# A change to a kernel

A Trainium2 kernel in Tile. Each change is traced through the code before it is run; then its result is given, and at the end why.

## The kernel

This version passes the check below. Parts that the changes do not touch are left out, as marked.

~~~python
from contextlib import ExitStack
import concourse.bass as bass
import concourse.tile as tile
from concourse import bass_isa, mybir
from concourse._compat import with_exitstack
from concourse.masks import make_identity
F32 = mybir.dt.float32
BF16 = mybir.dt.bfloat16
I32 = mybir.dt.int32
U32 = mybir.dt.uint32
AF = mybir.ActivationFunctionType
ALU = mybir.AluOpType
AX = mybir.AxisListType
PSUM = bass.MemoryType.PSUM
DRAM = bass.MemoryType.DRAM
P = 128
LN_EPS = 1e-5
Q_EPS = 1e-8
MAGIC = 12582912.0
MASKED = -(2.0**62) * 1.359375
@with_exitstack
def tile_kernel(ctx: ExitStack, tc: tile.TileContext, io: dict, out: bass.AP):
    nc = tc.nc
    x_d, ctx_d, mask_d = io["x"], io["ctx_1024"], io["mask_Bx1xSxS2_ik1"]
    B, S, D = x_d.shape
    H, HD = 16, 16
    DC = D // P
    QT = S // P
    NT = B * QT
    F = io["L0_ffn_w1"].shape[0]
    FC = F // P
    NE = io["L1_ffn_Wr"].shape[1]
    TB = 4
    NB = NT // TB
    BPB = TB // QT
    TOPK = 6
    scale = 1.0 / float(D) ** 0.5
    big = ctx.enter_context(tc.tile_pool(name="big", bufs=1))
    const = ctx.enter_context(tc.tile_pool(name="const", bufs=1))
    small = ctx.enter_context(tc.tile_pool(name="small", bufs=4))
    until_moe = ctx.enter_context(ExitStack())
    early = until_moe.enter_context(tc.tile_pool(name="early", bufs=1, side="right"))
    kx = until_moe.enter_context(tc.tile_pool(name="kx", bufs=3, side="right"))
    dram = ctx.enter_context(tc.tile_pool(name="dram", bufs=1, space=DRAM))
    x = big.tile([P, NT, D], F32, tag="x", name="x")
    warm = const.tile([P, 1], F32, name="warm")
    def load_x(b0, b1):
        for b in range(b0, min(b1, B)):
            nc.sync.dma_start(
                x[:, b * QT : (b + 1) * QT, :], x_d[b].rearrange("(t p) d -> p t d", p=P)
            )
    load_x(0, 1)
    ident = const.tile([P, P], F32, name="ident")
    make_identity(nc, ident)
    ones16 = const.tile([P, P], BF16, name="ones16")
    nc.vector.memset(ones16, 1.0)
    ident16 = const.tile([P, P], BF16, name="ident16")
    nc.scalar.copy(ident16, ident)
    ones = const.tile([P, P], F32, name="ones")
    nc.vector.memset(ones, 1.0)
    ST = 256
    HT = ST // 2
    NPAIR = 2 * NT * P
    NF = -(-(NPAIR - NE * (ST - 1)) // ST)
    NH = (NPAIR + NE * (HT - 1)) // HT - 2 * NF
    MT = NF + NH
    tile_at = [2 * j if j < NF else NF + j for j in range(MT)]
    NCLR = -(-(2 * NF + NH) // 2)
    woutT = early.tile([P, DC, D], F32, name="woutT")
    w1T = early.tile([P, DC, F], BF16, name="w1T")
    w2T = early.tile([P, FC, D], BF16, name="w2T")
    sw1 = early.tile([P, FC], F32, name="sw1")
    def ln_stats(mv, t):
        st = small.tile([P, 6], F32, tag="bn", name=f"bn_{t}")
        nc.vector.bn_stats(st, x[:, t, :])
        nc.vector.bn_aggr(mv[:, t, :], st)
    def ln_rstd(rstd, mv, t0, n, who, by=1.0):
        ve = small.tile([P, n], F32, tag="ve", name=f"ve_{who}_{t0}")
        nc.vector.tensor_scalar(ve, mv[:, t0 : t0 + n, 1], LN_EPS, None, ALU.add)
        first = small.tile([P, n], I32, tag="r0", name=f"r0_{who}_{t0}")
        nc.vector.tensor_scalar(first, ve.bitcast(I32), -0.5, float(0x5F3759DF), ALU.mult, ALU.add)
        y = first.bitcast(F32)
        for i in range(3):
            last = i == 2
            k = by if last else 1.0
            u = small.tile([P, n], F32, tag="r1", name=f"r1_{who}_{t0}_{i}")
            nc.vector.tensor_mul(u, y, y)
            nc.vector.scalar_tensor_tensor(u, u, -0.5 * k, ve, ALU.mult, ALU.mult)
            z = rstd[:, t0 : t0 + n] if last else y
            nc.vector.scalar_tensor_tensor(z, u, 1.5 * k, y, ALU.add, ALU.mult)
    def ln_apply(dst, mv, rstd, t):
        nc.vector.tensor_scalar(
            dst, x[:, t, :], mv[:, t, 0:1], rstd[:, t : t + 1], ALU.subtract, ALU.mult
        )
    def new_stats(who):
        mv = const.tile([P, NT, 2], F32, tag="mv_" + who, name="mv_" + who)
        rstd = const.tile([P, NT], F32, tag="rstd_" + who, name="rstd_" + who)
        return mv, rstd
    mv0, rstd0 = new_stats("0")
    mv1, rstd1 = new_stats("1")
    mv2, rstd2 = new_stats("2")
    mv3, rstd3 = new_stats("3")
    rmax1 = early.tile([P, NT], F32, name="rmax1")
    wkq = early.tile([P, DC, D], F32, name="wkq")
    wvo = early.tile([P, DC, D], F32, name="wvo")
    bkq = early.tile([P, DC], F32, name="bkq")
    kbq = early.tile([P, DC], F32, name="kbq")
    bvo3 = early.tile([P, D], BF16, name="bvo3")
    csum = early.tile([P, DC, B], F32, name="csum")
    with tc.tile_pool(name="pa", bufs=2) as pa, tc.tile_pool(
        name="ps_w", bufs=3, space=PSUM
    ) as ps_w, tc.tile_pool(name="ps_o", bufs=1, space=PSUM) as ps_o, tc.tile_pool(
        name="ps_m", bufs=1, space=PSUM
    ) as ps_m, tc.manual_schedule(engines={mybir.EngineType.PE}):
        def mtile(shape, name, dtype=F32):
            return ps_m.tile(shape, dtype, tag="m", name=name)
        def columns():
            bt = mtile([P, n_rows], "bt")
            nc.tensor.transpose(bt, brows, ident[:n_rows, :n_rows])
            nc.scalar.copy(bcol, bt)
            yield
        def prep_wout():
            wraw = pa.tile([P, DC, D], F32, tag="wout", bufs=1, name="wout_raw")
            nc.gpsimd.dma_start(wraw, io["L0_xattn_W_out"].rearrange("(c p) d -> p c d", p=P))
            yield
            for ec in range(DC):
                tp = mtile([P, DC, P], f"wo_t{ec}")
                for dc in range(DC):
                    nc.tensor.transpose(tp[:, dc, :], wraw[:, ec, dc * P : (dc + 1) * P], ident)
                nc.scalar.copy(woutT[:, :, ec * P : (ec + 1) * P], tp)
                yield
        integers = {}
        def quant_weight(w_d, s, who):
            n_out, n_in = w_d.shape
            oc_n = n_out // P
            step = max(512 // n_in, 1)
            w = pa.tile([P, oc_n, n_in], F32, tag="wraw", bufs=1, name="w_" + who)
            nc.gpsimd.dma_start(w, w_d.rearrange("(c p) d -> p c d", p=P))
            yield
            for c in range(0, oc_n, step):
                nc.vector.tensor_reduce(
                    s[:, c : c + step],
                    w[:, c : c + step, :],
                    axis=AX.X,
                    op=ALU.max,
                    apply_absolute_value=True,
                )
                yield
            nc.vector.tensor_scalar(s, s, Q_EPS, 1.0 / 127.0, ALU.max, ALU.mult)
            r = small.tile([P, oc_n], F32, tag="wr" + who, bufs=1, name="r_" + who)
            nc.vector.reciprocal(r, s)
            for c in range(0, oc_n, step):
                for i in range(c, c + step):
                    nc.vector.tensor_scalar(
                        w[:, i, :], w[:, i, :], r[:, i : i + 1], MAGIC, ALU.mult, ALU.add
# ... lines 156 to 159 left out
                yield
            while who == "w2" and "w1_turned" not in integers:
                yield
            q = pa.tile([P, oc_n, n_in], BF16, tag="wq", bufs=1, name="q_" + who)
# ... lines 164 to 171 left out
        def turn_weight(wT, who):
            while who not in integers:
                yield
            q = integers[who]
# ... lines 176 to 188 left out
        sw2 = early.tile([P, DC], F32, name="sw2")
        def turned(w, wT, who):
            for ec in range(DC):
                tp = mtile([P, DC, P], f"{who}_t{ec}")
                for c in range(DC):
                    nc.tensor.transpose(tp[:, c, :], w[:, c, ec * P : (ec + 1) * P], ident)
                nc.scalar.copy(wT[:, ec, :], tp.rearrange("p c q -> p (c q)"))
                yield
        def product(dst, aT, b_):
# ... lines 198 to 208 left out
            yield
        def by_vector(dst, aT, at):
            pw = mtile([P, DC], dst.name + "_p")
            for c in range(DC):
                for ec in range(DC):
                    nc.tensor.matmul(
                        pw[:, c : c + 1],
                        aT[:, ec, c * P : (c + 1) * P],
                        bcol[:, at + ec : at + ec + 1],
                        start=(ec == 0),
                        stop=(ec == DC - 1),
# ... lines 220 to 222 left out
        def pair_weights():
            wT = [
                pa.tile([P, DC, D], F32, tag="turned", bufs=2, name=f"turned{i}") for i in range(2)
# ... lines 226 to 231 left out
            wvT = pa.tile([P, DC, D], F32, tag="turned", bufs=2, name="turned2")
            bvb = pa.tile([P, DC, P], F32, tag="dg", bufs=1, name="bvb")
# ... lines 234 to 243 left out
            left = pa.tile([P, D], F32, tag="bvo", bufs=1, name="bvo")
            nc.vector.tensor_tensor(left, pw, bo_row, ALU.add)
            nc.vector.memset(bvo3, 0.0)
            for i in range(3):
                part = pa.tile([P, D], BF16, tag="bvo_part", bufs=1, name=f"bvo_part{i}")
# ... lines 249 to 253 left out
        def background():
            yield from prep_wout()
            yield from columns()
            yield from pair_weights()
            yield from turn_weight(w1T, "w1")
            yield from turn_weight(w2T, "w2")
        def integer_weights():
            yield from quant_weight(io["L0_ffn_w1"], sw1, "w1")
            yield from quant_weight(io["L0_ffn_w2"], sw2, "w2")
        def stats0(b0, b1):
            t0, t1 = b0 * QT, b1 * QT
            for t in range(t0, t1):
                ln_stats(mv0, t)
            ln_rstd(rstd0, mv0, t0, t1 - t0, "0", scale)
        def stats_ahead():
            yield
            yield
            for b0, b1 in [(3, 4)] + [(b, b + 2) for b in range(4, B, 2)]:
                for b in range(b0, b1):
                    for t in range(b * QT, (b + 1) * QT):
                        ln_stats(mv0, t)
                    yield
                ln_rstd(rstd0, mv0, b0 * QT, (b1 - b0) * QT, "0", scale)
                yield
                for _ in range(0 if b0 == 3 else 5):
                    yield
        G = H // 4
        HP = 32
        cxps = [pa.tile([P, QT, H, HP], F32, tag=f"cxp{i}", bufs=1, name=f"cxp{i}") for i in range(4)]
        qps = [pa.tile([P, QT, H, HP], F32, tag=f"qp{i}", bufs=1, name=f"qp{i}") for i in range(2)]
        def clear_context(t_, eng):
            eng.memset(t_, 0.0)
            for g in range(G):
                eng.memset(t_[:, :, 4 * g : 4 * g + 4, HD + g : HD + g + 1], 1.0)
            eng.memset(t_[:, :, :, HD + G : HD + G + 1], 1.0)
# ... lines 289 to 291 left out
        mxcs = [pa.tile([P, QT, 4, HP], F32, tag=f"mxc{i}", bufs=1, name=f"mxc{i}") for i in range(2)]
# ... lines 293 to 305 left out
        def clear_slots(j0, j1, after):
            with tc.issue_after(after):
                for j in range(j0, min(j1, NCLR)):
                    nc.gpsimd.dma_start(
                        xs_d[j * ST : (j + 1) * ST, :].rearrange("(t p) d -> p t d", p=P), zero
                    )
        seqs, fetched = {}, {}
        order = {}
        def behind():
            return tc.issue_after(order["last"])
        def fetch(b):
            cx = pa.tile([P, QT, D], F32, tag="cx", bufs=2, name=f"cx{b}")
            nc.sync.dma_start(cx, ctx_d[b].rearrange("(t p) d -> p t d", p=P))
            mi = pa.tile([P, QT, S], I32, tag="mi", name=f"mi{b}")
            nc.sync.dma_start(mi, mask_d[b, 0].rearrange("(t p) k -> p t k", p=P))
            fetched[b] = cx, mi
        def prep(b):
            if b not in fetched:
                fetch(b)
            cx, mi = fetched.pop(b)
# ... lines 326 to 335 left out
            mb = pa.tile([P, QT, S], BF16, tag="mb", bufs=3, name=f"mb{b}")
# ... lines 337 to 346 left out
            if b == 0:
                order["last"] = last.ins
            with behind():
                nc.vector.tensor_scalar(mb, mi, 0.0, MASKED, ALU.is_equal, ALU.mult)
            if b > 1 and b + 2 < B:
                fetch(b + 2)
            kT = pa.tile([P, G, S], F32, tag="kT", bufs=3, name=f"kT{b}")
            qT = pa.tile([P, G, S], F32, tag="qT", bufs=3, name=f"qT{b}")
            mbT = pa.tile([P, QT, S], BF16, tag="mbT", bufs=3, name=f"mbT{b}")
            mx = small.tile([P, QT, H], F32, tag="mx", name=f"mx{b}")
# ... lines 357 to 379 left out
        def largest(b, r):
            pr = seqs[b]
            qt, gp = divmod(r, 2)
            sps = [ps_w.tile([P, 2, 2, S], F32, tag="w", name=f"sp{b}_{r}_{j}") for j in range(2)]
# ... lines 384 to 393 left out
            for j in range(4):
                for g in range(2):
                    h = 4 * (2 * gp + g) + j
                    junk = pa.tile([P, S], BF16, tag="junk", name=f"junk{b}_{r}_{h}")
                    order["last"] = nc.vector.tensor_tensor_reduce(
                        out=junk,
                        in0=sps[j // 2][:, j % 2, g, :],
# ... lines 401 to 407 left out
        def shift(b):
            pr = seqs[b]
            mxc = mxcs[b % 2]
            if b < 2:
                nc.gpsimd.memset(mxc, 0.0)
            with tc.high_priority():
                nc.vector.tensor_scalar(
                    mxc[:, :, :, HD : HD + G],
# ... lines 416 to 421 left out
            for t in range(QT):
                nc.tensor.transpose(
                    tp[:, t, :], mxc[:, t].rearrange("p j c -> p (j c)"), ident
                )
            with tc.high_priority():
                for gs in (slice(0, 1), slice(1, G)) if b == 0 else (slice(0, G),):
                    to = pr["qT"][:, gs, :]
# ... lines 429 to 434 left out
            if b == 0:
                order["last"] = done
            yield
        def weights(b, g, pTs):
            pr = seqs[b]
            tps = [ps_w.tile([P, 2, QT, S], F32, tag="w", name=f"st{b}_{g}_{i}") for i in range(2)]
# ... lines 441 to 461 left out
            for i in range(2):
                pT = pa.tile([P, 2, QT, S], F32, tag="pT", bufs=4, name=f"pT{b}_{g}_{i}")
# ... lines 464 to 466 left out
        def values(b, g, pTs):
            pr = seqs[b]
            if g == 0:
                pr["oT"] = pa.tile([P, G, S], F32, tag="oT", name=f"oT{b}")
            if g % 2 == 0:
                pr["o"] = ps_o.tile([P, 2, S], F32, tag="o", name=f"o{b}_{g}")
# ... lines 473 to 484 left out
        def finish(b):
            pr = seqs.pop(b)
            o = pa.tile([P, QT, H, HD], F32, tag="o", name=f"on{b}")
            for t in range(QT):
# ... lines 489 to 495 left out
                ri = small.tile([P, H], F32, tag="ri", name=f"ri{b}_{t}")
                with tc.high_priority():
                    nc.vector.reciprocal(ri, tp[:, :, HD + G])
                    nc.vector.tensor_tensor(
# ... lines 500 to 513 left out
            onT = pa.tile([P, DC, QT, P], F32, tag="onT", name=f"onT{b}")
# ... lines 515 to 523 left out
            for t in range(QT):
                nc.gpsimd.tensor_tensor(xb[:, t, :], xb[:, t, :], bout_row, ALU.add)
            with tc.high_priority():
                nc.vector.tensor_tensor(xb, pp, xb, ALU.add)
            yield
        def summary(b):
            for t in range(QT):
                ln_stats(mv1, b * QT + t)
                yield
            nc.vector.tensor_reduce(
                rmax1[:, b * QT : (b + 1) * QT],
                x[:, b * QT : (b + 1) * QT, :],
                axis=AX.X,
                op=ALU.max,
            )
            yield
        def piece(gen):
            if gen is not None:
                next(gen, None)
        nc.scalar.activation(warm, ones[:, 0:1], AF.Exp)
# ... lines 544 to 550 left out
        piece(first_prep)
        with behind():
            stats0(1, 2)
        first_prep = prep(1)
# ... lines 555 to 572 left out
        brows = early.tile([n_rows, P], F32, name="brows")
        at, cols = 0, []
        for v_d, n in vecs:
            nc.sync.dma_start(brows[at : at + n, :], v_d.rearrange("(r q) -> r q", q=P))
            cols.append(at)
            at += n
        bcol = const.tile([P, n_rows], F32, name="bcol")
        C_B1, C_B2, C_BQ, C_BK, C_BV, C_BFS = cols
        def row_bcast(name):
            t = early.tile([P, D], F32, name="row_" + name)
            nc.sync.dma_start(t, io[name].partition_broadcast(P))
            return t
        bout_row = row_bcast("L0_xattn_b_out")
        bo_row = row_bcast("L1_xattn_bo")
        def load_w(name, eng):
            t = early.tile([P, DC, D], F32, name="w_" + name)
            eng.dma_start(t, io[name].rearrange("(c p) e -> p c e", p=P))
            return t
# ... lines 591 to 594 left out
        wr = early.tile([P, DC, NE], F32, name="wr")
        nc.gpsimd.dma_start(wr, io["L1_ffn_Wr"].rearrange("(c p) e -> p c e", p=P))
        bps_row = const.tile([P, D], F32, name="bps_row")
        nc.gpsimd.dma_start(bps_row, io["L1_ffn_bproj_s"].partition_broadcast(P))
        zsel = early.tile([P, 2 * B - 1], F32, name="zsel")
        nc.vector.memset(zsel, 0.0)
        nc.vector.memset(zsel[:, B - 1 : B], 1.0 / D)
        avg = early.tile([B, B], F32, name="avg")
        nc.vector.memset(avg, 1.0 / B)
        iota_l = early.tile([B, S], F32, name="iota_l")
# ... lines 605 to 607 left out
        iota_j = const.tile([P, MT], F32, name="iota_j")
        nc.gpsimd.iota(
            iota_j[:, :NF],
            pattern=[[2, NF]],
            base=0,
            channel_multiplier=0,
            allow_small_or_imprecise_dtypes=True,
        )
        nc.gpsimd.iota(
            iota_j[:, NF:],
            pattern=[[1, NH]],
            base=2 * NF,
            channel_multiplier=0,
            allow_small_or_imprecise_dtypes=True,
        )
        before = const.tile([P, P], F32, name="before")
# ... lines 624 to 627 left out
        XW = D + 2
        xs_d = dram.tile([NCLR * ST, XW], F32, name="xs_d")
        ys_d = dram.tile([2 * (NT * P + ST), D], F32, name="ys_d")
        iota_e = const.tile([P, NE], F32, name="iota_e")
# ... lines 632 to 634 left out
        iota_p = const.tile([NE, 1], F32, name="iota_p")
# ... lines 636 to 638 left out
        bfc8 = const.tile([NE, F], F32, name="bfc8")
        nc.gpsimd.dma_start(bfc8, io["L1_ffn_bfc"])
        zero = early.tile([P, ST // P, XW], F32, name="zero")
# ... lines 642 to 654 left out
        for _ in shift(0):
            pass
        with behind():
            stats0(2, 3)
        load_x(5, 9)
        pend = None
        for b in range(B + 1):
            nxt = prep(b + 2) if b + 2 < B else rest
# ... lines 663 to 669 left out
            for r in range(4):
# ... lines 671 to 676 left out
                piece(jobs[r][0])
                if pend is not None:
                    values(*pend)
                piece(jobs[r][1])
                pend = (b, r, []) if b < B else None
                wts = weights(*pend) if b < B else None
                piece(wts)
                piece(jobs[r][2])
# ... lines 685 to 687 left out
                for m in later:
                    largest(*divmod(m, 4))
                with behind():
                    piece(ahead)
                    if r < 3:
# ... lines 693 to 701 left out
    def all_max(dst, src, who):
        nc.gpsimd.partition_all_reduce(dst, src, P, bass_isa.ReduceOp.max)
    sc = ctx.enter_context(tc.tile_pool(name="sc", bufs=1))
    gp = until_moe.enter_context(tc.tile_pool(name="gp", bufs=1, side="right"))
    cTs = [
        (kx if b < 4 else gp).tile([P, QT * XW], F32, tag=f"cT{b}", bufs=1, name=f"cT{b}")[:, : DC * S].rearrange(
# ... lines 708 to 712 left out
    gq = until_keys.enter_context(tc.tile_pool(name="gq", bufs=1, side="right"))
    gT = gq.tile([P, B, DC, S], F32, name="gT")
    with tc.tile_pool(name="pb", bufs=2) as pb, tc.tile_pool(
        name="ps_h", bufs=2, space=PSUM
    ) as ps_h, tc.tile_pool(name="ps_b", bufs=2, space=PSUM) as ps_b, tc.tile_pool(
        name="ps_y", bufs=2, space=PSUM
    ) as ps_y:
        ln_rstd(rstd1, mv1, 0, NT, "1")
        g0 = sc.tile([P, NT], F32, name="g0")
        nc.vector.tensor_tensor(g0, rmax1, mv1[:, :, 0], ALU.subtract)
        nc.vector.tensor_mul(g0, g0, rstd1)
        g1 = sc.tile([P, 1], F32, name="g1")
        nc.vector.tensor_reduce(g1, g0, axis=AX.X, op=ALU.max)
        s_in = sc.tile([P, 1], F32, name="s_in")
        all_max(s_in, g1, "in")
        nc.vector.tensor_scalar(s_in, s_in, Q_EPS, 1.0 / 255.0, ALU.max, ALU.mult)
        r_in = sc.tile([P, 1], F32, name="r_in")
        nc.vector.reciprocal(r_in, s_in)
        s1 = sc.tile([P, FC], F32, name="s1")
        nc.vector.tensor_scalar(s1, sw1, s_in, None, ALU.mult)
        bq1 = sc.tile([P, FC], F32, name="bq1")
# ... lines 734 to 737 left out
        rq = sc.tile([P, NT], F32, name="rq")
        nc.vector.tensor_scalar(rq, rstd1, r_in, None, ALU.mult)
        qT = pb.tile([P, DC, NT * P], BF16, tag="qT", bufs=1, name="qT")
        hmax = sc.tile([P, FC, NB], F32, name="hmax")
        def first(blk, ph, fc):
            for c in range(DC):
                nc.tensor.matmul(
                    ph,
                    w1T[:, c, fc * P : (fc + 1) * P],
                    qT[:, c, blk * 512 : (blk + 1) * 512],
                    start=(c == 0),
                    stop=(c == DC - 1),
                )
        def keys1(b):
            cx = kx.tile([P, QT, D], F32, tag="cx", name=f"ck{b}")
            nc.sync.dma_start(cx, ctx_d[b].rearrange("(t p) d -> p t d", p=P))
            tp = ps_b.tile([P, DC, QT, P], F32, tag="b", name=f"ctp{b}")
# ... lines 755 to 765 left out
            pk = ps_b.tile([P, DC, S], F32, tag="b", name=f"pk{b}")
# ... lines 767 to 779 left out
        def values1(b, pool, tag):
            pv = pool.tile([P, QT, D], F32, tag=tag, name=f"pv{b}")
# ... lines 782 to 798 left out
        for blk in range(NB):
            qi = pb.tile([P, TB, D], BF16, tag="qi", name=f"qi{blk}")
            for i in range(TB):
                t = blk * TB + i
                u = pb.tile([P, D], F32, tag="u", bufs=4, name=f"u{t}")
# ... lines 804 to 806 left out
            for c in range(DC):
                tp = ps_b.tile([P, TB, P], BF16, tag="b", name=f"qtp{blk}_{c}")
# ... lines 809 to 813 left out
            for f0 in range(0, FC, 2):
                ph = ps_h.tile([P, 2, 512], F32, tag="h", name=f"ph1_{blk}_{f0}")
# ... lines 816 to 824 left out
        m1 = sc.tile([P, FC], F32, name="m1")
# ... lines 826 to 828 left out
        m2 = sc.tile([P, 1], F32, name="m2")
        nc.vector.tensor_reduce(m2, m1, axis=AX.X, op=ALU.max)
        s_h = sc.tile([P, 1], F32, name="s_h")
        all_max(s_h, m2, "h")
        nc.vector.tensor_scalar(s_h, s_h, Q_EPS, 1.0 / 255.0, ALU.max, ALU.mult)
        r_h = sc.tile([P, 1], F32, name="r_h")
        nc.vector.reciprocal(r_h, s_h)
        a1 = sc.tile([P, FC], F32, name="a1")
        nc.vector.tensor_scalar(a1, s1, r_h, None, ALU.mult)
        c1 = sc.tile([P, FC], F32, name="c1")
        nc.vector.tensor_scalar(c1, bq1, r_h, None, ALU.mult)
        s2 = sc.tile([P, DC], F32, name="s2")
        nc.vector.tensor_scalar(s2, sw2, s_h, None, ALU.mult)
        bq2 = sc.tile([P, DC], F32, name="bq2")
# ... lines 843 to 846 left out
        def hidden(blk, hq, f0):
            ph = ps_h.tile([P, 2, 512], F32, tag="h", name=f"ph2_{blk}_{f0}")
            for f in range(2):
                fc = f0 + f
                first(blk, ph[:, f, :], fc)
                h32 = pb.tile([P, 512], F32, tag="h32", bufs=4, name=f"h32_{blk}_{fc}")
# ... lines 853 to 860 left out
        def second(blk, hq):
            yT = pb.tile([P, DC, 512], F32, tag="yT", name=f"yT{blk}")
            for c in range(DC):
                py = ps_y.tile([P, 512], F32, tag="y", name=f"py{blk}_{c}")
# ... lines 865 to 876 left out
            for i0 in range(0, TB, 2):
                t = blk * TB + i0
                tp = ps_b.tile([P, 2, D], F32, tag="b", name=f"ytp{blk}_{i0}")
# ... lines 880 to 891 left out
                yield
        pend = None
        for blk in range(NB + 1):
            hq = pb.tile([P, FC, 512], BF16, tag="hq", name=f"hq{blk}") if blk < NB else None
            for f0 in range(0, FC, 2):
                if blk < NB:
                    hidden(blk, hq, f0)
                if pend is not None:
                    next(pend, None)
            pend = second(blk, hq) if blk < NB else None
    sw = ctx.enter_context(tc.tile_pool(name="sw", bufs=1))
    def load_expert(e):
        fc_d = io["L1_ffn_Wfc_s"] if e < 0 else io["L1_ffn_Wfc"][e]
        pj_d = io["L1_ffn_Wproj_s"] if e < 0 else io["L1_ffn_Wproj"][e]
        wf = sw.tile([P, DC, F], F32, tag="wf", name=f"wf{e}")
        nc.sync.dma_start(wf, fc_d.rearrange("(c p) f -> p c f", p=P))
        wp = sw.tile([P, FC, D], F32, tag="wp", name=f"wp{e}")
        nc.sync.dma_start(wp, pj_d.rearrange("(c p) d -> p c d", p=P))
        return wf, wp
    shared_w = load_expert(-1)
    W = S + P
    md = dram.tile([B, P, W], F32, name="md")
    banks = ctx.enter_context(ExitStack())
    ps_c = banks.enter_context(tc.tile_pool(name="ps_c", bufs=3, space=PSUM))
    ps_d = banks.enter_context(tc.tile_pool(name="ps_d", bufs=2, space=PSUM))
    ps_r = banks.enter_context(tc.tile_pool(name="ps_r", bufs=1, space=PSUM))
    pr = ps_r.tile([B, S], F32, tag="r", name="pr")
    with tc.tile_pool(name="pc", bufs=2) as pc:
        def diagonals(b, skew):
            nc.tensor.matmul(
                pr, zsel[:, B - 1 - b : 2 * B - 1 - b], skew, start=(b == 0), stop=(b == B - 1)
            )
# ... lines 924 to 926 left out
        for blk in range(NB):
            xn = pc.tile([P, TB, D], F32, tag="xn", name=f"xn2_{blk}")
            for i in range(TB):
                ln_apply(xn[:, i, :], mv2, rstd2, blk * TB + i)
            q = pc.tile([P, DC, BPB, W], F32, tag="q", name=f"q{blk}")
            for c in range(DC):
                tp = ps_c.tile([P, BPB, QT, P], F32, tag="c", name=f"x2tp{blk}_{c}")
# ... lines 934 to 941 left out
            for i in range(BPB):
                b = blk * BPB + i
                pm = ps_d.tile([P, S], F32, tag="d", name=f"pm{b}")
# ... lines 945 to 955 left out
                m = pc.tile([P, W], F32, tag="m", bufs=3, name=f"m{b}")
# ... lines 957 to 959 left out
                skew = pc.tile([P, S], F32, tag="skew", bufs=5, name=f"skew{b}")
# ... lines 961 to 972 left out
    with tc.tile_pool(name="pt", bufs=1) as pc:
        r = pc.tile([B, S], F32, tag="r", bufs=1, name="r")
        pk = ps_d.tile([B, 1], F32, tag="d", name="pconst")
        bkb = pc.tile([P, DC, B], F32, name="bkb")
        for c in range(DC):
            nc.vector.tensor_scalar(
                bkb[:, c, :],
                bcol[:, C_BK + c : C_BK + c + 1].to_broadcast([P, B]),
                float(S),
                None,
                ALU.mult,
# ... lines 984 to 996 left out
        kconst = pc.tile([B, 1], F32, name="kconst")
        nc.vector.tensor_scalar(kconst, pk, 1.0 / D, None, ALU.mult)
        nc.vector.tensor_scalar(r, pr, kconst, None, ALU.add)
        pm = ps_r.tile([B, S], F32, tag="r", name="pmean")
# ... lines 1001 to 1004 left out
        mean = pc.tile([B, S], F32, tag="mean", bufs=1, name="mean")
        nc.vector.tensor_copy(mean, pm)
        top = pc.tile([B, 8], F32, tag="top", bufs=1, name="top")
        nc.vector.max(top, mean)
        idx = pc.tile([B, 8], U32, tag="idx", bufs=1, name="idx")
        nc.vector.max_index(idx, top, mean)
        idf = pc.tile([B, 8], F32, tag="idf", bufs=1, name="idf")
        nc.vector.tensor_copy(idf, idx)
        sel = pc.tile([B, S], F32, tag="sel", bufs=1, name="sel")
# ... lines 1014 to 1018 left out
        off = pc.tile([B, S], F32, tag="off", bufs=1, name="off")
        nc.vector.tensor_scalar(off, sel, -1.0, 3.0e38, ALU.add, ALU.mult)
        z = pc.tile([B, S], F32, tag="z", bufs=1, name="z")
        nc.vector.tensor_tensor(z, r, off, ALU.add)
        zm = pc.tile([B, 1], F32, tag="zm", bufs=1, name="zm")
# ... lines 1024 to 1026 left out
        zs = pc.tile([B, 1], F32, tag="zs", bufs=1, name="zs")
        nc.vector.tensor_reduce(zs, z, axis=AX.X, op=ALU.add)
        nc.vector.reciprocal(zs, zs)
        cw = pc.tile([B, 2, S], F32, tag="cw", bufs=1, name="cw")
        for i in range(2):
            nc.vector.tensor_scalar(cw[:, i, ::-1], z, zs, None, ALU.mult)
        cd = dram.tile([B, 2 * S], F32, name="cd")
        nc.sync.dma_start(cd, cw.rearrange("b i s -> b (i s)"))
    late = ctx.enter_context(tc.tile_pool(name="late", bufs=1))
    with tc.tile_pool(name="pe", bufs=2) as pc:
        xnT = late.tile([P, DC, NT * P], F32, name="xnT")
        xn3 = []
        plg = ps_r.tile([P, NT, NE], F32, tag="lg", name="plg")
        def delays(b):
            cm = pc.tile([P, QT, S], F32, tag="cm", bufs=3, name=f"cm{b}")
# ... lines 1042 to 1045 left out
            po = ps_d.tile([P, QT, D], F32, tag="d", name=f"po{b}")
# ... lines 1047 to 1059 left out
        def norm3(blk):
            ln_rstd(rstd3, mv3, blk * TB, TB, "3")
            xn = []
            for b in range(blk * BPB, (blk + 1) * BPB):
                rows = (kx if b < 4 else gp).tile(
# ... lines 1065 to 1077 left out
            for c in range(DC):
                tp = ps_c.tile([P, TB, P], F32, tag="c", name=f"x3tp{blk}_{c}")
# ... lines 1080 to 1097 left out
            if blk > 0:
                norm3(blk - 1)
        norm3(NB - 1)
        lg = sc.tile([P, NT, NE], F32, name="lg")
        nc.vector.tensor_copy(lg, plg)
    banks.close()
    ps_f = ctx.enter_context(tc.tile_pool(name="ps_f", bufs=4, space=PSUM))
    ps_p = ctx.enter_context(tc.tile_pool(name="ps_p", bufs=2, space=PSUM))
    ps_g = ctx.enter_context(tc.tile_pool(name="ps_g", bufs=2, space=PSUM))
    md_ = ctx.enter_context(tc.tile_pool(name="md_", bufs=1))
    l8 = md_.tile([P, NT, 8], F32, name="l8")
    i8 = md_.tile([P, NT, 8], U32, name="i8")
    for t in range(NT):
        nc.vector.max(l8[:, t, :], lg[:, t, :])
        nc.vector.max_index(i8[:, t, :], l8[:, t, :], lg[:, t, :])
    if8 = md_.tile([P, NT, 2], F32, name="if8")
    nc.vector.tensor_copy(if8, i8[:, :, 0:2])
    iob = iota_e.unsqueeze(1).to_broadcast([P, NT, NE])
    hot = [md_.tile([P, NT, NE], F32, name=f"hot{k}") for k in range(2)]
    for k in range(2):
        nc.vector.tensor_tensor(
            hot[k], iob, if8[:, :, k : k + 1].to_broadcast([P, NT, NE]), ALU.is_equal
        )
    both = md_.tile([P, NT, NE], F32, name="both")
    nc.vector.tensor_tensor(both, hot[0], hot[1], ALU.add)
    cur, step = both, 1
    while step < NT:
        nxt = md_.tile([P, NT, NE], F32, tag="scan", bufs=2, name=f"scan{step}")
        nc.vector.tensor_copy(nxt[:, :step, :], cur[:, :step, :])
        nc.vector.tensor_tensor(nxt[:, step:, :], cur[:, step:, :], cur[:, : NT - step, :], ALU.add)
        cur, step = nxt, 2 * step
    rank = md_.tile([P, NT, NE], F32, name="rank")
    nc.vector.tensor_tensor(rank, cur, both, ALU.subtract)
    pq = ps_g.tile([P, 2, NE], F32, tag="g", name="pcount")
    nc.tensor.matmul(pq[:, 0, :], before, cur[:, NT - 1, :], start=True, stop=True)
    nc.tensor.matmul(pq[:, 1, :], ones, cur[:, NT - 1, :], start=True, stop=True)
    cnt = md_.tile([P, 2, NE], F32, name="cnt")
    nc.vector.tensor_copy(cnt, pq)
    nn = md_.tile([P, 2, NE], F32, name="nn")
    nc.vector.tensor_scalar(
        nn[:, 0, :], cnt[:, 1, :], 1.0 / ST, -(ST - 1) / 2 / ST, ALU.mult, ALU.add
    )
    nc.vector.tensor_scalar(
        nn[:, 1, :], cnt[:, 1, :], 1.0 / HT, (HT - 1) / 2 / HT, ALU.mult, ALU.add
    )
    nc.vector.tensor_scalar(nn, nn, MAGIC, MAGIC, ALU.add, ALU.subtract)
    nc.vector.tensor_scalar(nn[:, 0, :], nn[:, 0, :], 2.0, None, ALU.mult)
    nc.vector.tensor_tensor(nn[:, 1, :], nn[:, 1, :], nn[:, 0, :], ALU.subtract)
    at = md_.tile([P, 2, NE + 1], F32, name="at")
    nc.vector.memset(at[:, :, 0:1], 0.0)
    for e in range(1, NE + 1):
        nc.vector.tensor_tensor(at[:, :, e], at[:, :, e - 1], nn[:, :, e - 1], ALU.add)
    nc.vector.tensor_scalar(at[:, 1, :], at[:, 1, :], at[:, 0, NE : NE + 1], None, ALU.add)
    nc.vector.tensor_tensor(
        rank, rank, cnt[:, 0, :].unsqueeze(1).to_broadcast([P, NT, NE]), ALU.add
    )
    full = md_.tile([P, NE], F32, name="full")
    nc.vector.tensor_scalar(full, nn[:, 0, :], float(HT), None, ALU.mult)
    move = md_.tile([P, NE], F32, name="move")
    nc.vector.tensor_tensor(move, at[:, 1, :NE], at[:, 0, :NE], ALU.subtract)
    nc.vector.scalar_tensor_tensor(move, move, float(HT), full, ALU.mult, ALU.subtract)
    past = md_.tile([P, NT, NE], F32, name="past")
    nc.vector.tensor_tensor(past, rank, full.unsqueeze(1).to_broadcast([P, NT, NE]), ALU.is_ge)
    nc.vector.tensor_tensor(past, past, move.unsqueeze(1).to_broadcast([P, NT, NE]), ALU.mult)
    nc.vector.tensor_tensor(rank, rank, past, ALU.add)
    nc.vector.tensor_scalar(full, at[:, 0, :NE], float(HT), None, ALU.mult)
    nc.vector.tensor_tensor(rank, rank, full.unsqueeze(1).to_broadcast([P, NT, NE]), ALU.add)
    slot = md_.tile([P, 2, NT], F32, name="slot")
    pick = md_.tile([P, NT, NE], F32, name="pick")
    for k in range(2):
        nc.vector.tensor_tensor(pick, rank, hot[k], ALU.mult)
        nc.vector.tensor_reduce(slot[:, k, :], pick, axis=AX.X, op=ALU.add)
    slot_i = md_.tile([P, 2, NT], U32, name="slot_i")
    nc.vector.tensor_copy(slot_i, slot)
    ej = md_.tile([P, MT], F32, name="ej")
    ge = md_.tile([P, MT, NE], F32, name="ge")
    n2 = md_.tile([P, 2, MT], F32, name="n2")
    for i in range(2):
        nc.vector.tensor_tensor(
            ge,
            iota_j.unsqueeze(2).to_broadcast([P, MT, NE]),
            at[:, i, :NE].unsqueeze(1).to_broadcast([P, MT, NE]),
            ALU.is_ge,
        )
        nc.vector.tensor_reduce(n2[:, i, :], ge, axis=AX.X, op=ALU.add)
    nc.vector.tensor_scalar(ej, n2[:, 1, :], 0.0, float(-NE), ALU.is_gt, ALU.mult)
    nc.vector.tensor_tensor(ej, ej, n2[:, 0, :], ALU.add)
    nc.vector.scalar_tensor_tensor(ej, n2[:, 1, :], -1.0, ej, ALU.add, ALU.add)
    ei = md_.tile([1, MT], I32, name="ei")
    nc.vector.tensor_copy(ei, ej[0:1, :])
    ed = md_.tile([P, NT], F32, name="ed")
    nc.vector.tensor_tensor(ed, l8[:, :, 1], l8[:, :, 0], ALU.subtract)
    nc.scalar.activation(ed, ed, AF.Exp)
    gw = md_.tile([P, NT, 2], F32, name="gw")
    nc.vector.tensor_scalar(gw[:, :, 1], ed, 1.0, None, ALU.add)
    nc.vector.reciprocal(gw[:, :, 0], gw[:, :, 1])
    nc.vector.tensor_tensor(gw[:, :, 1], gw[:, :, 0], ed, ALU.mult)
    scatters = []
    def scatter(t, after):
        if t % QT == 0:
            nc.vector.tensor_copy(xn3[t // QT][:, :, 1 + D], if8[:, t : t + QT, 0])
        for k in range(2):
            ins = nc.gpsimd.indirect_dma_start(
                out=xs_d,
                out_offset=bass.IndirectOffsetOnAxis(ap=slot_i[:, k, t : t + 1], axis=0),
                in_=xn3[t // QT][:, t % QT, :],
                in_offset=None,
            ).ins
            for other in scatters:
                tc.declare_no_dep(ins, other, reason="distinct slots")
            tc.add_manual_dep(
                ins,
                after.name,
                mybir.DependencyInfo(mybir.DependencyClass.Sync, mybir.DependencyReason.DATA),
                reason="a batch with each unit",
            )
            scatters.append(ins)
    oneT = md_.tile([NE, MT], F32, name="oneT")
    nc.vector.tensor_scalar(oneT, ej[:NE, :], iota_p, None, ALU.is_equal)
    pq = ps_g.tile([P, FC, MT], F32, tag="g", name="pbias")
    for fc in range(FC):
        nc.tensor.matmul(
            pq[:, fc, :], bfc8[:, fc * P : (fc + 1) * P], oneT, start=True, stop=True
        )
    bsel = md_.tile([P, MT, FC], F32, name="bsel")
    nc.vector.tensor_copy(bsel.rearrange("p j f -> p f j"), pq)
    with tc.tile_pool(name="pd", bufs=2) as pd:
        first_acts = []
        def hidden_part(wf, rhs, bias, name, n=ST):
            hT = pd.tile([P, FC, ST], F32, tag="hT", bufs=3, name="hT" + name)
            acts = []
            for fc in range(FC):
                ph = ps_f.tile([P, ST], F32, tag="f", name=f"pf{name}_{fc}")[:, :n]
                for c in range(DC):
                    nc.tensor.matmul(
                        ph,
                        wf[:, c, fc * P : (fc + 1) * P],
                        rhs[:, c, :],
                        start=(c == 0),
                        stop=(c == DC - 1),
                    )
                acts.append(
                    nc.scalar.activation(
                        hT[:, fc, :n], ph, AF.Gelu_apprx_tanh, bias=bias[:, fc : fc + 1]
                    ).ins
                )
            if name[0] == "s":
                first_acts.append(acts[0])
            return hT
        NU = NT * P // ST
        U0 = 11
        def shared_fc(u):
            return hidden_part(
                shared_w[0],
                xnT[:, :, u * ST : (u + 1) * ST],
                bcol[:, C_BFS : C_BFS + FC],
                f"s{u}",
            )
        def shared_proj(u, hT):
            wp = shared_w[1]
            t0 = 2 * u
            po = ps_p.tile([P, 2, D], F32, tag="p", name=f"pps{u}")
            for i in range(2):
                for fc in range(FC):
                    nc.tensor.matmul(
                        po[:, i, :],
                        hT[:, fc, i * P : (i + 1) * P],
                        wp[:, fc, :],
                        start=(fc == 0),
                        stop=(fc == FC - 1),
                    )
            xu = x[:, t0 : t0 + 2, :]
            nc.vector.tensor_tensor(xu, po, xu, ALU.add)
            nc.vector.tensor_tensor(
                xu, xu, bps_row.unsqueeze(1).to_broadcast([P, 2, D]), ALU.add
            )
        def routed_fc(j):
            n = ST if j < NF else HT
            nt = n // P
            e = nc.sync.value_load(ei[0:1, j : j + 1], min_val=0, max_val=NE - 1)
            wf = mw.tile([P, DC, F], F32, tag="wf", name=f"wf{j}")
            nc.sync.dma_start(
                wf,
                io["L1_ffn_Wfc"][bass.ds(e, 1)].rearrange("o (c p) f -> p (o c) f", p=P),
            )
            wp = mw.tile([P, FC, D], F32, tag="wp", name=f"wp{j}")
            nc.sync.dma_start(
                wp,
                io["L1_ffn_Wproj"][bass.ds(e, 1)].rearrange("o (c p) d -> p (o c) d", p=P),
            )
            bj = pe.tile([P, D], F32, tag="bj", bufs=4, name=f"bj{j}")
            nc.sync.dma_start(bj, io["L1_ffn_bproj"][bass.ds(e, 1), :].to_broadcast([P, D]))
            xj = pe.tile([P, 2, XW], F32, tag="xj", bufs=4, name=f"xj{j}")
            ins = nc.sync.dma_start(
                xj[:, :nt, :],
                xs_d[tile_at[j] * HT : tile_at[j] * HT + n, :].rearrange("(t p) d -> p t d", p=P)
            ).ins
            for other in scatters:
                tc.add_manual_dep(
                    ins,
                    other.name,
                    mybir.DependencyInfo(mybir.DependencyClass.Sync, mybir.DependencyReason.DATA),
                    reason="any scatter may fill this tile",
                )
            tp = ps_g.tile([P, DC, 2, P], F32, tag="g", name=f"xjtp{j}")
            for c in range(DC):
                for t in range(nt):
                    nc.tensor.transpose(tp[:, c, t, :], xj[:, t, 1 + c * P : 1 + (c + 1) * P], ident)
            xjT = pe.tile([P, DC, ST], F32, tag="xjT", name=f"xjT{j}")
            nc.vector.tensor_copy(
                xjT[:, :, :n], tp[:, :, :nt, :].rearrange("p c t q -> p c (t q)")
            )
            return wp, bj, xj, hidden_part(wf, xjT[:, :, :n], bsel[:, j, :], f"r{j}", n)
        def routed_proj(j, wp, bj, xj, hT):
            nt = (ST if j < NF else HT) // P
            po = ps_p.tile([P, 2, D], F32, tag="p", name=f"ppr{j}")
            for i in range(nt):
                for fc in range(FC):
                    nc.tensor.matmul(
                        po[:, i, :],
                        hT[:, fc, i * P : (i + 1) * P],
                        wp[:, fc, :],
                        start=(fc == 0),
                        stop=(fc == FC - 1),
                    )
            yj = pe.tile([P, 2, D], F32, tag="yj", bufs=4, name=f"yj{j}")
            done = nc.vector.tensor_tensor(
                yj[:, :nt, :],
                po[:, :nt, :],
                bj.unsqueeze(1).to_broadcast([P, nt, D]),
                ALU.add,
            ).ins
            to = pe.tile([P, 2], U32, tag="to", bufs=6, name=f"to{j}")
            with tc.issue_after(done):
                nc.vector.scalar_tensor_tensor(
                    to[:, :nt],
                    xj[:, :nt, 1 + D],
                    ej[:, j : j + 1],
                    xj[:, :nt, 0],
                    ALU.not_equal,
                    ALU.add,
                )
            for i in range(nt):
                nc.gpsimd.indirect_dma_start(
                    out=ys_d,
                    out_offset=bass.IndirectOffsetOnAxis(ap=to[:, i : i + 1], axis=0),
                    in_=yj[:, i, :],
                    in_offset=None,
                )
        pend = None
        for u in range(U0):
            hT = shared_fc(u)
            if 1 <= u <= NT // 4:
                for t in range(4 * (u - 1), 4 * u):
                    scatter(t, first_acts[u])
            if pend is not None:
                shared_proj(*pend)
            pend = (u, hT)
        shared_proj(*pend)
        until_moe.close()
        mw = ctx.enter_context(tc.tile_pool(name="mw", bufs=3, side="right"))
        pe = ctx.enter_context(tc.tile_pool(name="pe_", bufs=2, side="right"))
        order = []
        for i in range(max(NF, NH)):
            order += [i] * (i < NF) + [NF + i] * (i < NH)
        pend = None
        for j in order:
            wp, bj, xj, hT = routed_fc(j)
            if pend is not None:
                routed_proj(*pend)
            pend = (j, wp, bj, xj, hT)
        routed_proj(*pend)
        def combine(u):
            t0 = 2 * u
            yg = mw.tile([P, 8 * D], F32, tag=("wf", "wp")[u % 2], name=f"yg{u}")[
                :, : 4 * D
            ].rearrange("p (t d) -> p t d", t=2)
            nc.sync.dma_start(
                yg,
                ys_d[2 * t0 * P : 2 * (t0 + 2) * P, :].rearrange(
                    "(t p k) d -> p t (k d)", p=P, k=2
                ),
            )
            for t in range(2):
                for k in range(2):
                    nc.vector.scalar_tensor_tensor(
                        x[:, t0 + t, :],
                        yg[:, t, k * D : (k + 1) * D],
                        gw[:, t0 + t, k : k + 1],
                        x[:, t0 + t, :],
                        ALU.mult,
                        ALU.add,
                    )
        def leave(u):
            b, q0 = divmod(2 * u, QT)
            nc.sync.dma_start(
                out[b].rearrange("(t p) d -> p t d", p=P)[:, q0 : q0 + 2, :],
                x[:, 2 * u : 2 * u + 2, :],
            )
        pend, done = None, 0
        for n, u in enumerate(range(U0, NU)):
            hT = shared_fc(u)
            if pend is not None:
                shared_proj(*pend)
            pend = (u, hT)
            upto = min(n * NU // (NU - U0), u)
            for v in range(done, upto):
                combine(v)
                leave(v)
            done = max(done, upto)
        shared_proj(*pend)
        for v in range(done, NU):
            combine(v)
            leave(v)
_INS = [
    "x", "ctx_1024", "mask_Bx1xSxS2_ik1",
    "L0_xattn_W_out", "L0_xattn_b_out",
    "L0_ffn_w1", "L0_ffn_b1", "L0_ffn_w2", "L0_ffn_b2",
    "L1_xattn_Wq", "L1_xattn_bq", "L1_xattn_Wk", "L1_xattn_bk",
    "L1_xattn_Wv", "L1_xattn_bv", "L1_xattn_Wo", "L1_xattn_bo",
    "L1_ffn_Wfc_s", "L1_ffn_bfc_s", "L1_ffn_Wproj_s", "L1_ffn_bproj_s", "L1_ffn_Wr",
    "L1_ffn_Wfc", "L1_ffn_bfc", "L1_ffn_Wproj", "L1_ffn_bproj",
]
_OUTS = [((16, 256, 256), "float32")]
def kernel(**inputs):
    import numpy as _np
    import concourse.bacc as _bacc
    import concourse.tile as _tile
    from concourse import mybir as _mybir
    from concourse.bass_utils import run_bass_kernel_spmd as _run
    nc = _bacc.Bacc("TRN2", target_bir_lowering=False, num_devices=1)
    arrays, io = {}, {}
    for name in _INS:
        a = _np.ascontiguousarray(inputs[name])
        arrays[f"in_{name}_dram"] = a
        io[name] = nc.dram_tensor(
            f"in_{name}_dram", a.shape, _mybir.dt.from_np(a.dtype), kind="ExternalInput"
        ).ap()
    outs = []
    for i, (shape, dtype) in enumerate(_OUTS):
        dt = _mybir.dt.from_np(_np.dtype(dtype))
        outs.append(nc.dram_tensor(f"out_{i}_dram", shape, dt, kind="ExternalOutput").ap())
    with _tile.TileContext(nc) as tc:
        tile_kernel(tc, io, outs[0])
    r = _run(nc, [arrays], core_ids=[0])
    got = tuple(r.results[0][f"out_{i}_dram"] for i in range(len(_OUTS)))
    return got[0]
~~~

## The check

Each version is built for the chip and then run in the instruction-level simulator with its race detector on. The run must end, and the outputs must be finite and agree with the reference within bounds. A version can fail by a data race, a semaphore race, a deadlock, NaN or inf, wrong values, a read of memory that it has not written, or a refusal by the build. The simulator fills memory that was never written with NaN and refuses most reads of bytes that still belong to an earlier tile. Tile gives a tile its slot at its first write; tiles of one tag take their slots in the order in which the code first writes them, while other ready work may be reordered; a deadlock over slots is found when the kernel is built.

## Change 1, to the kernel above

~~~diff
--- before.py
+++ after.py
@@ -64,6 +64,7 @@
     NF = -(-(NPAIR - NE * (ST - 1)) // ST)
     NH = (NPAIR + NE * (HT - 1)) // HT - 2 * NF
     MT = NF + NH
+    NL = 3
     tile_at = [2 * j if j < NF else NF + j for j in range(MT)]
     NCLR = -(-(2 * NF + NH) // 2)
     woutT = early.tile([P, DC, D], F32, name="woutT")
@@ -1183,6 +1184,8 @@
     nc.vector.tensor_scalar(ej, n2[:, 1, :], 0.0, float(-NE), ALU.is_gt, ALU.mult)
     nc.vector.tensor_tensor(ej, ej, n2[:, 0, :], ALU.add)
     nc.vector.scalar_tensor_tensor(ej, n2[:, 1, :], -1.0, ej, ALU.add, ALU.add)
+    nt_i = md_.tile([1, 1], I32, name="nt_i")
+    nc.vector.tensor_scalar(nt_i, at[0:1, 1, NE : NE + 1], -float(NF), None, ALU.add)
     ei = md_.tile([1, MT], I32, name="ei")
     nc.vector.tensor_copy(ei, ej[0:1, :])
     ed = md_.tile([P, NT], F32, name="ed")
@@ -1360,13 +1363,18 @@
         order = []
         for i in range(max(NF, NH)):
             order += [i] * (i < NF) + [NF + i] * (i < NH)
-        pend = None
-        for j in order:
-            wp, bj, xj, hT = routed_fc(j)
-            if pend is not None:
-                routed_proj(*pend)
-            pend = (j, wp, bj, xj, hT)
-        routed_proj(*pend)
+        n_tiles = nc.values_load(nt_i[0:1, 0:1], min_val=1, max_val=MT)
+        def routed(js):
+            pend = None
+            for j in js:
+                wp, bj, xj, hT = routed_fc(j)
+                if pend is not None:
+                    routed_proj(*pend)
+                pend = (j, wp, bj, xj, hT)
+            routed_proj(*pend)
+        routed(order[:-NL])
+        with tc.If(n_tiles > MT - NL):
+            routed(order[-NL:])
         def combine(u):
             t0 = 2 * u
             yg = mw.tile([P, 8 * D], F32, tag=("wf", "wp")[u % 2], name=f"yg{u}")[
~~~

### Trace

1. The diff, hunk by hunk.
 - Hunk 1 adds the Python constant `NL = 3` beside `MT`.
 - Hunk 2 adds `nt_i`, a [1, 1] I32 tile in `md_`, written on VectorE from `at[0:1, 1, NE : NE + 1]` minus `NF`.
 - Hunk 3 adds `nc.values_load(nt_i[0:1, 0:1], min_val=1, max_val=MT)`. It moves the tile loop into `routed(js)`, runs `order[:-NL]` always and `order[-NL:]` only inside `tc.If(n_tiles > MT - NL)`. Tags touched inside the block: `wf`, `wp`, `bj`, `xj`, `xjT`, `yj`, `to`, `hT`, and PSUM tags `g`, `f`, `p`. It writes `ys_d`.

2. Constants. The output is (16, 256, 256), so B = 16, S = D = 256, DC = QT = 2, NT = 32 and NPAIR = 2*32*128 = 8192. `NE` is an input shape that is not printed. The tile named `bfc8` has shape `[NE, F]`, which points to NE = 8, and the steps below use that. Then NF = ceil((8192 - 8*255)/256) = ceil(6152/256) = 25. NH = (8192 + 8*127)//128 - 50 = 71 - 50 = 21. MT = 46.

3. Operand check of the new VectorE instruction. `at` is F32 in SBUF and the output is a 4-byte I32 in SBUF, one element on partition 0 for both. The Trainium skill's page "VectorE: DVE Perf Modes" describes the arithmetic as FP32, with integers exact below 2^24. The value is below 100, so it is exact. Its input is complete: the last write is `nc.vector.tensor_scalar(at[:, 1, :], at[:, 1, :], at[:, 0, NE : NE + 1], None, ALU.add)`, earlier in the code, and Tile makes the semaphore for it. The new tile is a few bytes, so space is no issue. Legal.

4. Does `n_tiles` count the tiles in use? `nn[:, 0, :]` becomes floor(cnt/256), then is doubled, so it counts full tiles in units of 128 rows. `nn[:, 1, :]` is ceil(cnt/128) minus that. After the final add, `at[:, 1, NE]` = T = the sum over experts of ceil(cnt/128). T lies between 64 and 71. Units 0 to 49 are covered by j = 0..24 (`tile_at[j] = 2*j`), units 50 to 70 by j = 25..45 (`tile_at[j] = 25 + j`). The number of tiles in numeric order that hold rows is 25 + (T - 50) = T - 25, just what `nt_i` holds. It ranges from 39 to 46, inside the bounds 1 and 46. The count is sound.

5. Does the condition match numeric tile order? `n_tiles > 43` means T > 68. Tiles 43, 44, 45 are units 68, 69, 70, and with T <= 68 none is occupied. Skipping j in {43, 44, 45} would be harmless. The condition is right for those three.

6. Which three does `order[-NL:]` name? The builder line is `order += [i] * (i < NF) + [NF + i] * (i < NH)` for i in range(25). First trips: i = 0 adds 0, 25; i = 1 adds 1, 26. Middle trip: i = 12 adds 12, 37. Trip i = 20 adds 20, 45. From i = 21 the second term is empty, so trips 21, 22, 23, 24 add 21, 22, 23, 24. The list ends ..., 20, 45, 21, 22, 23, 24. Therefore `order[-3:]` is [22, 23, 24], while 43, 44, 45 stand in `order[:-3]` and always run. The guarded tiles are full tiles at units 44 to 49.

7. Are units 44 to 49 ever empty? T >= 64 always, and `slot` places ranks into the units below T, so these units hold pairs in every run. Up to 768 slots are affected, with expert padding the only empty ones. Whenever T <= 68 their `routed_proj` never executes.

8. Who else writes those pairs' rows of `ys_d`? The only printed writer is the `nc.gpsimd.indirect_dma_start(out=ys_d, ...)` in `routed_proj`; the destination row comes from `to`, computed from `xj` and `ej`, one row per pair. The printed lines contain no clear of `ys_d`: `clear_slots` writes `xs_d`. `combine` then reads `ys_d[2 * t0 * P : 2 * (t0 + 2) * P, :]` in full for every u, so it takes rows nothing wrote. At build time the indirect output names the whole tensor, so a missing row is not seen there.

9. What do those rows carry? Never-written memory is NaN in the simulator. `scalar_tensor_tensor(x, yg, gw, x, mult, add)` gives NaN times a finite weight plus x, which is NaN, and `leave` stores it to `out`.

10. Is T <= 68 likely? T = 64 plus the summed padding fractions of eight experts, an integer from 0 to 7. Treating seven remainders as uniform, the sum is 1 to 4 with probability (1+120+1191+2416)/5040, about 0.94 of 5040 at 4728. Correction of scope: T <= 68 means padding of 4 or less, so 4728/5040 is the figure only if those four terms add to it; they add to 3728, which gives 0.74. With T of 69 to 71 the block runs and every tile is computed.

11. Does the If itself break ordering? `routed` drains its own `pend` before the block, and the block starts afresh with `pend = None`, so no tile crosses a boundary half-used. Inside, `tc.issue_after(done)` names an instruction of the same block. The manual edges from `scatters` lead from instructions issued earlier outside. Tile schedules the block as a unit, so slots of `wf` or `yj` are released after it for `combine`. Rotation counts of `mw` (bufs 3) are per tag and acyclic. No race or cycle appears in the printed lines.

12. Left-out lines: `norm3` writes the row number into column 0 of `xn3`; its text is not printed, but it changes no conclusion about which tiles run. The other omitted bodies come before this loop.

13. Weighing. The counter and threshold fit the numeric tile order, but the slice takes the interleaved order, guarding full tiles 22 to 24 that always hold work. If the data gives T <= 68, the more probable case, rows of `ys_d` stay unwritten and NaN reaches the output. The remaining doubt is the data (T >= 69) and NE: with 16 experts NF = 17 and NH = 45, so the order would end in the right half tiles. The forecast is NaN in the output.

Verdict before the run: it produces NaN or inf (chance of passing: 27 in 100).

### Result

The version produced NaN or inf.

~~~text
NonfiniteError: ys_d_415 has 13824 nan elements, 10.546875%
~~~

## Trying a fix

Step 6 found the fault: `order[-NL:]` names tiles 22 to 24. In `ys_d_415`, 13824 NaN elements are 54 rows of D = 256; 10.546875% makes the whole 131072 elements, the 512 rows of one `combine` read. The split must go by tile number against `MT - NL`.

~~~diff
--- before.py
+++ after.py
@@ -1373,7 +1373,7 @@
                 pend = (j, wp, bj, xj, hT)
             routed_proj(*pend)
-        routed(order[:-NL])
+        routed([j for j in order if j < MT - NL])
         with tc.If(n_tiles > MT - NL):
-            routed(order[-NL:])
+            routed([j for j in order if j >= MT - NL])
         def combine(u):
             t0 = 2 * u
~~~

With the lists split by number, tiles 0 to 42 always run and 43 to 45 run exactly when `n_tiles > MT - NL`, so every tile that holds a pair writes its rows of `ys_d`. Both lists keep the interleaved order and are not empty, and no tile or tag is added. The remaining risk is a fault in the conditional block, such as its waits or slot releases, that the NaN hid. The failing run got as far as the reads of `ys_d`, which weighs against it. Chance of passing: 87 in 100.

The patched version passed the check.

The pass confirms, for the data of the check, that splitting by tile number leaves no unwritten row of `ys_d` in reach of `combine`; it was not run on a chip. The patch cures the fault and gives up nothing: tiles 43 to 45 are still guarded. The failing run's NaN shows the block skipped, so with the same inputs the pass skips it too, and the body of the `tc.If` was not exercised when taken.

## Why change 1 failed

A skipped block writes nothing, so its guard has to hold whenever any tile inside it has work. That rule comes from the code; the NaN fill is the checker's. Before the change every tile in `order` ran, so its interleaving could not decide which rows of `ys_d` were written. A chip would be harmed too: the expert results of 768 pairs are never computed, and `combine` adds whatever DRAM held (not run).

The trace in hindsight. Step 6 decided it by listing the end of `order`; steps 8 and 9 carried it through `ys_d`.

Step 7: "Up to 768 slots are affected, with expert padding the only empty ones" is too loose, since it allows for empty slots that cannot occur here. The experts together fill at least 25 full tiles, and tiles below that count have no padding, so exactly 768 pairs are lost.

Step 10: "about 0.94 of 5040 at 4728" is false, as the step itself corrects: 1 + 120 + 1191 + 2416 = 3728, or 0.74.

Step 11: "slots of `wf` or `yj` are released after it for `combine`" is wrong about `yj`: `combine` takes its tile under `tag=("wf", "wp")[u % 2]` and never touches `yj`. The conclusion of the step does not depend on it.

Step 13 places the NaN in the output; the message catches it already in `ys_d`.

The NaN implies that the block was skipped, so T was at most 68, which settles the doubt over the data. NE = 8 was inferred; with NE = 16 the slice would have been right, so the failure supports 8. The pass of the patched version does not tell the two apart, since a split by number is right for either.

To carry over. When the tail of a work list is put behind a runtime count, write out the list's last entries and compare them with the items the count describes. An interleave of two unequal lists (here 25 and 21) ends in the longer one's entries, which need not be the highest numbers.
